# A change to a kernel

A Trainium2 kernel in raw Bass. Each change is traced through the code before it is run; then its result is given, and at the end why.

## The inputs

From the reference program:

~~~python
kernel_name = 'mk_audio_tower_d2_tok_audfeat1024_r4_a8d014'
~~~

The reference program's inputs, by name, type and shape:

~~~text
x: float32 [64, 32, 125]
L0_tok_W: float32 [256, 512]
L0_attn_W_qkv: float32 [256, 4096]
L0_attn_W_out: float32 [2048, 256]
L0_ffn_router_w: float32 [256, 8]
L0_ffn_w1: float32 [8, 256, 704]
L0_ffn_v1: float32 [8, 256, 704]
L0_ffn_w2: float32 [8, 704, 256]
L0_ffn_bias: float32 [256]
L1_attn_w_attn: float32 [256, 768]
L1_attn_b_attn: float32 [768]
L1_attn_la_attn: float32 [256, 16]
L1_attn_lb_attn: float32 [16, 768]
L1_attn_w_proj: float32 [256, 256]
L1_attn_b_proj: float32 [256]
L1_attn_la_proj: float32 [256, 16]
L1_attn_lb_proj: float32 [16, 256]
L1_attn_kv_scale: float32 []
L1_attn_kv_zero_point: float32 []
L1_ffn_W1: float32 [1024, 256]
L1_ffn_b1: float32 [1024]
L1_ffn_W2: float32 [256, 1024]
L1_ffn_b2: float32 [256]
~~~

## The kernel

This version passes the check below. Parts that the changes do not touch are left out, as marked.

~~~python
from contextlib import ExitStack
import concourse.bass as bass
from concourse import mybir
F32 = mybir.dt.float32
BF16 = mybir.dt.bfloat16
I32 = mybir.dt.int32
U32 = mybir.dt.uint32
ALU = mybir.AluOpType
ACT = mybir.ActivationFunctionType
AX = mybir.AxisListType
RMAX = bass.bass_isa.ReduceOp.max
P = 128
B, S, D = 64, 15, 256
T = B * S
NC = 2
TC = T // NC
GRP = 4 * S
# ... lines 18 to 20 left out
NT = T // 120
DK = D // P
# ... lines 23 to 25 left out
NE, F = 8, 704
# ... lines 27 to 29 left out
MAGIC = 1.5 * 2.0 ** 23
TOPK = 2
NH1, HD1 = 16, 16
NU = NT // 2
LORA, LORA_SCALE = 16, 2.0
H1 = 1024
HM = H1 // P
HALF = P // 2
NHALF = (TOPK * T) // HALF + NE
NSLOT = NHALF // 2
FH = F // 2
TT = 120
# ... lines 42 to 44 left out
def build(nc, a, out):
    ctx = ExitStack()
    with ctx:
        def sb(name, shape, dt=F32):
            return ctx.enter_context(nc.sbuf_tensor(name, shape, dt))
        def sem(name):
            return ctx.enter_context(nc.semaphore(name))
        ps = ctx.enter_context(nc.psum_tensor("ps", [P, 8, 512], F32))
# ... lines 53 to 56 left out
        ident = sb("ident", [P, P])
# ... lines 58 to 63 left out
        arena = sb("arena", [P, 12352])
        def cut(n0, n):
            return arena[:, n0:n0 + n]
# ... lines 67 to 84 left out
        ys = nc.dram_tensor("ys", (TOPK * T + NSLOT * P, D), F32, kind="Internal").ap()
# ... lines 86 to 90 left out
        y_sb = cut(6016, 512).rearrange("p (b d) -> p b d", b=2)
        y_got = cut(6528, 4096).rearrange("p (n t d) -> p n t d", n=TOPK, t=NT)
        up_b = cut(6528, DK * 2 * F).rearrange("p (k n) -> p k n", k=DK)
        down_b = hn_flat[:, 0:6 * D]
        def small(n0, n, rows=TT):
# ... lines 96 to 116 left out
        row_work = cut(5760, 2 * NSLOT).rearrange("p (n s) -> p n s", n=2)
        left = small(1206, 64).rearrange("p (t e) -> p t e", t=NT)
        row_hot = cut(3072, TOPK * NT * P // 2).bitcast(BF16).rearrange("p (i r) -> p i r", i=TOPK * NT)
        tile_hot = cut(4608, TOPK * NT * 5 * NSLOT // 2).bitcast(BF16).rearrange("p (i w s) -> p i w s", i=TOPK * NT, w=5)
# ... lines 121 to 127 stand in the diff
        expert_of = sb("expert_of", [1, NHALF], I32)
        router = sb("router", [P, DK, NE])
        ROUTE_COLS = TT + NE + NE * NE + NHALF + TOPK * NT + P
        route_const = cut(7808, ROUTE_COLS)[0:TT]
        dump_row = cut(7808 + ROUTE_COLS, NSLOT)
        before = route_const[:, 0:TT]
# ... lines 134 to 137 left out
        choice_no = half_no[:, 0:TOPK * NT]
        token_no = route_const[:, TT + NE + 64 + NHALF:TT + NE + 64 + NHALF + 1]
        row_no = route_const[:, TT + NE + 64 + NHALF + 16:ROUTE_COLS]
        ones = sb("ones", [TT, TT], BF16)
# ... lines 142 to 152 stand in the diff
        q1 = lay(0, 4096).rearrange("p (f s m) -> p f s m", f=DK, s=B)
        q1_sets = lay(0, 4096).rearrange("p (f s r q) -> p f s r q", f=DK, s=B, r=2)
        k1 = lay(4096, 7680).rearrange("p (j f t) -> p j f t", j=4, f=DK)
# ... lines 156 to 161 stand in the diff
        blocks1_parts = [lay(25856, 2048), cut(7680, 2048)]
        blocks1 = [part.rearrange("p (i m) -> p i m", i=16) for part in blocks1_parts]
        blocks1_rows = [part.rearrange("p (n k) -> p n k", k=GP) for part in blocks1_parts]
        oT1 = cut(512, 1920).rearrange("p (f t) -> p f t", f=DK)
        w_up = lay(28160, 2048)
        w_down = lay(30208, 2048)
        w_up_q = lay(32256, 1024).bitcast(BF16).rearrange("p (k n) -> p k n", k=DK)
        w_down_q = lay(33280, 1024).bitcast(BF16).rearrange("p (k n) -> p k n", k=HM)
# ... lines 170 to 177 stand in the diff
        hid_q = lay(12864, 3840).bitcast(BF16).rearrange("p (m t) -> p m t", m=HM)
        x_m = lay(18048, 1920).rearrange("p (k t) -> p k t", k=DK)
        out_sb = lay(20000, 1920).rearrange("p (k t) -> p k t", k=DK)
        tok_in, x_late_in = [sem(f"tok_in{k}") for k in range(KT_TOK // 2)], sem("x_late_in")
        pe_in, ident_in, mask0_in = sem("pe_in"), sem("ident_in"), sem("mask0_in")
        wqkv_in, wout_in, expert_in = sem("wqkv_in"), sem("wout_in"), sem("expert_in")
# ... lines 184 to 197 left out
        route_in, route_const_in, rows_stored = sem("route_in"), sem("route_const_in"), sem("rows_stored")
        logits_done, rows_turned, rows_copied = sem("logits_done"), sem("rows_turned"), sem("rows_copied")
# ... lines 200 to 205 left out
        x_loaded, y_stored = ([sem(f"{name}{b}") for b in range(2)] for name in ("x_loaded", "y_stored"))
        x_turned, x_copied = sem("x_turned"), sem("x_copied")
        up_done, gelu_done, hid_set = sem("up_done"), sem("gelu_done"), sem("hid_set")
        hid_turned, hidT_a, hidT_b = sem("hid_turned"), sem("hidT_a"), sem("hidT_b")
        down_done, y_copied = sem("down_done"), sem("y_copied")
        up_staged, down_staged = sem("up_staged"), sem("down_staged")
        got = [sem(f"got{c}") for c in range(NC)]
# ... lines 213 to 218 stand in the diff
            sem("proj1_done"), sem("qk1_copied"), sem("k1_step"), sem("k1_set"))
        v1_done, v1_biased, v1_step, v1_copied = sem("v1_done"), sem("v1_biased"), sem("v1_step"), sem("v1_copied")
        inv_set = sem("inv_set")
# ... lines 222 to 235 left out
        y_mixed, y_turned, h_moe = sem("y_mixed"), sem("y_turned"), sem("h_moe")
# ... lines 237 to 242 left out
        def bank(b, n=TC):
            return ps[:, b, 0:n]
# ... lines 245 to 257 left out
        def keep_warm(pe, n, b=7):
            for _ in range(n):
                pe.matmul(bank(b, P), mean_w[:, :], mean_w[:, :], start=True, stop=True)
# ... lines 261 to 309 left out
        def _(sp):
# ... lines 311 to 316 left out
            sp.dma_start(ident[:, :], a["identity"]).then_inc(ident_in, 16)
            sp.dma_start(mask0, a["mask0"]).then_inc(mask0_in, 16)
            sp.dma_start(w_out, a["w_out"][0]).then_inc(wout_in, 16)
# ... lines 320 to 325 stand in the diff
            def next_weights(i):
                sp.wait_ge(qk_done, 6 * i)
                sp.dma_start(w_qkv, a["w_qkv"][i]).then_inc(wqkv_in, 16)
            next_weights(1)
            sp.dma_start(experts[:, 1, :], a["experts"][1]).then_inc(expert_in, 16)
            with sp.Fori(2, NPAIR) as i:
# ... lines 332 to 335 left out
                sp.dma_start(experts[:, i, :], a["experts"][i]).then_inc(expert_in, 16)
            next_out_weights(NPAIR - 1)
# ... lines 338 to 357 stand in the diff
                    sp.dma_start(y_got[0:TT, n, 4 * c:4 * c + 4, :],
                                 ys[r0:r0 + TC, :].rearrange("(t p) d -> p t d", p=TT)).then_inc(got[c], 16)
            sp.wait_ge(down_done, NSLOT)
# ... lines 361 to 363 left out
            for c in range(NC):
                for m in range(DK):
                    sp.wait_ge(final[c], m + 1)
                    sp.dma_start(out[:, m, c * TC:(c + 1) * TC], out_sb[:, m, c * TC:(c + 1) * TC]).then_inc(out_done, 16)
            sp.wait_ge(out_done, 16 * NC * DK)
        @block.tensor
        def _(pe):
# ... lines 371 to 524 left out
            pe.matmul(pos, ones[:, :], chosen[:, NT, :].unsqueeze(1).broadcast_to([TT, NT + 1, NE]),
                      start=True, stop=False, skip_group_check=True)
            for t in range(NT):
                pe.matmul(pos[:, t + 1:NT + 1, :], ones[:, :],
                          chosen[:, t, :].unsqueeze(1).broadcast_to([TT, NT - t, NE]),
# ... lines 530 to 536 stand in the diff
                        pe.wait_ge(hot_set, i // NT + 1)
                    mm = pe.matmul(out, row_hot[0:TT, i, :],
                                   tile_hot[0:TT, i, columns, :].rearrange("p w s -> p (w s)"),
# ... lines 540 to 546 stand in the diff
            def turn_rows(u, b):
                pe.wait_ge(x_loaded[b], 16 * u + 16)
                for k in range(DK):
                    mm = pe.transpose(ps[:, 7, k * P:(k + 1) * P], x_in_sb[:, b, k * P:(k + 1) * P], ident[:, :])
                mm.then_inc(x_turned, 1)
            def up(t, b, e, banks, both=True):
                if both:
                    pe.wait_ge(up_staged, 2 * t + banks[0] // 2 + 1)
                for j in banks:
# ... lines 556 to 562 left out
                    mm.then_inc(up_done, 1)
# ... lines 564 to 576 left out
            def down(t, b, first=False, both=True):
# ... lines 578 to 592 left out
                mm.then_inc(down_done, 1)
# ... lines 594 to 605 left out
                if at > 0:
                    down(t - 1, 1 - b, at == 1)
# ... lines 608 to 613 stand in the diff
                expert_tile(u, 0)
                expert_tile(u, 1)
# ... lines 616 to 638 stand in the diff
            ln_pe_var(pe, 2, 0)
            keep_warm(pe, 4, 0)
# ... lines 641 to 652 left out
            def values1(c):
# ... lines 654 to 656 left out
                for t in range(4 * c, 4 * c + 4):
                    for k in range(DK):
                        mm = pe.matmul(ps[:, value_bank(t // 2), (t % 2) * D:(t % 2 + 1) * D],
                                       hn[:, k, 2 * t:2 * t + 2, :], w_att[:, k, 2 * D:3 * D],
                                       start=(k == 0), stop=(k == DK - 1))
                    if t % 2:
                        mm.then_inc(v1_done, 1)
# ... lines 664 to 670 stand in the diff
                pe.wait_ge(k1_half, c + 1)
                pe.wait_ge(k1_set, c + 1)
                pe.matmul(bank(u).rearrange("p (n k) -> p n k", k=S), ident_b[:, :],
                          mask1_b.unsqueeze(1).broadcast_to([P, 2 * NH1, S]), start=True, stop=False,
                          skip_group_check=True)
                for g in range(4):
                    for f in range(DK):
                        for i in range(4):
                            seq = (4 * u + g) * 4 + i
                            at = (g * DK + f) * GRP
                            mm = pe.matmul(ps[32 * i:32 * i + 32, u, at:at + GRP].rearrange("p (j k) -> p j k", j=4),
                                           q1[:, f, seq, :], k1[:, :, f, seq * S:(seq + 1) * S], start=False, stop=True,
                                           skip_group_check=True)
# ... lines 684 to 789 left out
        def _(act):
# ... lines 791 to 797 left out
            def copy_qk(i, c, first, banks):
                for n in range(3):
# ... lines 800 to 804 left out
                    else:
                        act.activation(qT[:, c * GC:(c + 1) * GC, n - 1, 0:GRP],
                                       bank(banks[n]).rearrange("p (g q) -> p g q", g=GC), ACT.Copy,
                                       scale=HD0 ** -0.5).then_inc(qk_copied, 1)
# ... lines 809 to 819 left out
            def copy_values(i, first):
# ... lines 821 to 823 left out
                for half in range(2):
                    for r in range(2):
                        ins = act.activation(
# ... lines 827 to 855 left out
            def copy_rows(c):
                for n in range(2 * c, 2 * c + 2):
                    act.wait_ge(rows_turned, n + 1)
                    act.activation(hn_rows[0:TT, 2 * n:2 * n + 2, :], ps[0:TT, n, :], ACT.Copy).then_inc(rows_copied, 1)
            ln_act_square(act, 1, 0)
            ln_act_sqrt(act, 1, 0)
            ln_act_square(act, 1, 1)
# ... lines 863 to 868 stand in the diff
            copy_rows(1)
            def copy_x(t, b):
                act.wait_ge(x_turned, t + 1)
                act.activation(x_T[:, b, :, :], bank(7, D), ACT.Copy).then_inc(x_copied, 1)
            def stage_down(t, at=2):
                e = act.value_load(expert_of[0:1, bass.ds(2 * t + 1, 1)], min_val=0, max_val=NE - 1)
                if at > 1:
                    act.wait_ge(down_done, t)
                act.activation(down_b, experts[:, e, W2_AT:W2_AT + 6 * D], ACT.Copy).then_inc(down_staged, 1)
            def expert_tile(t, b, at=2):
                for j in range(2):
                    act.wait_ge(up_done, 4 * t + j + 1)
                    act.activation(hid[:, b, j * FH:(j + 1) * FH], bank(j, FH), ACT.Gelu).then_inc(gelu_done, 1)
# ... lines 882 to 884 left out
                if at != 3:
                    copy_x(t + 1, 1 - b)
# ... lines 887 to 892 stand in the diff
            expert_tile(0, 0, at=0)
            expert_tile(1, 1, at=1)
            with act.Fori(1, NSLOT // 2) as u:
                expert_tile(2 * u, 0)
                expert_tile(2 * u + 1, 1)
# ... lines 898 to 903 stand in the diff
                ln_act_sqrt(act, 2, c)
            def copy_k1(c):
                for i in range(2):
                    act.wait_ge(proj1_done, 4 * c + i + 1)
                    act.activation(kq[:, c, i, :], bank(i if c == 0 else 5 + 2 * i), ACT.Relu,
                                   bias=b_k[:, i:i + 1], scale=inv_scale).then_inc(qk1_copied, 1)
            def copy_q1(c):
                if c == 0:
                    act.wait_ge(lay_zeroed, 1)
                for i in range(2):
# ... lines 914 to 922 stand in the diff
                act.activation(k1[:, 3, :, c * TC:(c + 1) * TC], kq[:, c, :, :], ACT.Copy,
# ... lines 924 to 930 stand in the diff
                            v1B[64 * r:64 * r + 64, GC * c + half:GC * (c + 1):2, :, HD1 * r:HD1 * (r + 1)],
                            v1[64 * half:64 * half + 64, 4 * c:4 * c + 4, :]
                            .rearrange("p t (n r d) -> p t n r d", r=2, d=HD1)[:, :, :, r, :], ACT.Identity,
                            bias=minus_zero[64 * half:64 * half + 64])
# ... lines 935 to 938 left out
            def copy_probs1(u):
                for n in range(4) if u < NU - 1 else (0, 2):
# ... lines 941 to 943 left out
                    act.activation(pT1_banks[:, u % 2, n, :], ps[:, turn_bank(u, n), :], ACT.Copy).then_inc(pt1_copied, 1)
            def copy_out1(u):
                act.wait_ge(pv1_done, u + 1)
                act.activation(oT1[:, :, u * 4 * GRP:(u + 1) * 4 * GRP],
# ... lines 948 to 954 stand in the diff
            copy_k1(1)
# ... lines 956 to 981 left out
            for c in range(NC):
                act.activation(x_m[:, :, c * TC:(c + 1) * TC], hn_dense[:, :, c * TC:(c + 1) * TC], ACT.Copy,
                               bias=MAGIC, scale=q_stat[:, 28:29]).then_inc(x_rounded, 1)
            for m in range(HM):
                act.wait_ge(up1_done, m + 1)
                act.activation(hid1[:, m, :].rearrange("p (c t) -> p c t", c=NC),
                               ps[:, 2 * (m % 4):2 * (m % 4) + 2, 0:TC], ACT.Gelu, bias=b_up[:, m:m + 1],
                               scale=q_stat[:, 20:21]).then_inc(hid1_set, 1)
            act.wait_ge(hid_inv, 1)
            for n in range(HM):
                c, m = n // 4, n % 4 * 2
                part = hid1[:, m:m + 2, c * TC:(c + 1) * TC]
# ... lines 994 to 1000 left out
        def _(dve):
# ... lines 1002 to 1017 left out
            def rows(c):
# ... lines 1019 to 1104 left out
            for n in range(TOPK):
                rest = left if n else prob
# ... lines 1107 to 1138 left out
            for n in range(TOPK):
                dve.tensor_tensor(row_hot[0:TT, n * NT:(n + 1) * NT, :], over(slot_row[:, n * NT:(n + 1) * NT], 2, [TT, NT, P]),
                                  over(row_no, 1, [TT, NT, P]), ALU.is_equal).then_inc(hot_set, 1)
# ... lines 1142 to 1155 left out
            for w in range(3):
                i = dve.tensor_tensor(tile_hot[0:TT, :, 2 + w, :], tile_is[0:TT], over(gate_parts[:, w, :], 2, hot), ALU.mult)
            i.then_inc(gate_hot_set, 1)
            step(dve.tensor_scalar(empty, number, 0.0, None, ALU.is_equal))
# ... lines 1160 to 1166 stand in the diff
                                             ALU.add, ALU.add).then_inc(h_moe, 1)
            def gate_values(t, b):
                for j in range(2):
                    dve.wait_ge(gelu_done, 2 * t + j + 1)
                    dve.wait_ge(up_done, 4 * t + j + 3)
                    part = hid[:, b, j * FH:(j + 1) * FH]
                    dve.tensor_tensor(part, bank(2 + j, FH), part, ALU.mult).then_inc(hid_set, 1)
            def copy_turned(t, b):
                dve.wait_ge(hid_turned, 2 * t + 2)
                dve.tensor_copy(hid_T[:, b, 4, :], ps[:, 5, 0:P])
                dve.tensor_copy(hid_T[0:F - 5 * P, b, 5, :], ps[0:F - 5 * P, 5, P:2 * P]).then_inc(hidT_b, 1)
            def copy_y(u, b, first=False):
                dve.wait_ge(down_done, 2 * u + b + 1)
                if not first:
                    dve.wait_ge(y_stored[b], 16 * u)
                dve.tensor_scalar(y_sb[:, b, :], bank(6, D), slot_gate[:, bass.ds(2 * u + b, 1)], None, ALU.mult)\
                    .then_inc(y_copied, 1)
            def stage_up(t, part, e, first=False):
                if not first:
                    dve.wait_ge(up_done, 4 * t - 2 + 2 * part)
                dve.tensor_copy(up_b[:, :, part * F:(part + 1) * F],
                                experts[:, e, 0:DK * 2 * F].rearrange("p (k n) -> p k n", k=DK)
                                [:, :, part * F:(part + 1) * F]).then_inc(up_staged, 1)
            def second_expert(t):
                return dve.value_load(expert_of[0:1, bass.ds(2 * t + 1, 1)], min_val=0, max_val=NE - 1)
            def expert_tile(u, b, at=2):
# ... lines 1193 to 1198 left out
                gate_values(t, b)
                if at != 3:
# ... lines 1201 to 1206 stand in the diff
            e = second_expert(0)
            for part in range(2):
                stage_up(0, part, e, first=True)
            dve.wait_ge(gates_turned, 1)
            dve.memset(hid_T[HALF:P, :, 5, :], 0.0)
            dve.tensor_copy(slot_gate[:, :], ps[:, 5, 0:NSLOT]).then_inc(gates_set, 1)
            for n in range(1, 3):
                dve.wait_ge(gates_set, n)
                dve.tensor_tensor(slot_gate[:, :], slot_gate[:, :], ps[:, 5, n * NSLOT:(n + 1) * NSLOT],
# ... lines 1216 to 1254 stand in the diff
                ln_dve_invert(dve, 2, c)
                ln_dve_scale(dve, 2, c)
            def keys1(c):
                part = kq[:, c, :, :]
                dve.wait_ge(qk1_copied, 4 * c + 2)
                dve.tensor_scalar(part, part, 255.0, MAGIC, ALU.min, ALU.add).then_inc(k1_step, 1)
                dve.wait_ge(k1_step, 2 * c + 1)
                dve.tensor_scalar(part, part, MAGIC, kv_zero, ALU.subtract, ALU.subtract).then_inc(k1_step, 1)
                dve.wait_ge(k1_step, 2 * c + 2)
                for j in range(3):
                    ins = dve.tensor_scalar(k1[:, j, :, c * TC:(c + 1) * TC], part, quarter[:, j:j + 1], None, ALU.mult)
                ins.then_inc(k1_half, 1)
            def bias_values1(c):
                for n in range(2 * c, 2 * c + 2):
                    dve.wait_ge(v1_done, n + 1)
                    dve.scalar_tensor_tensor(v1[:, 2 * n:2 * n + 2, :],
                                             ps[:, value_bank(n), :].rearrange("p (t n) -> p t n", t=2), inv_scale,
                                             b_v_levels.unsqueeze(1).broadcast_to([P, 2, D]),
                                             ALU.mult, ALU.add).then_inc(v1_biased, 1)
            def values1(c):
                part = v1[:, 4 * c:4 * c + 4, :]
# ... lines 1276 to 1278 left out
                dve.tensor_scalar(part, part, MAGIC + 255.0, MAGIC, ALU.min, ALU.subtract).then_inc(v1_step, 1)
            def stats1(u, n):
                return stat1[:, u, n, :].unsqueeze(2).broadcast_to([P, 2 * NH1, S])
            def less_max1(u):
                rows = sc1[:, u, :, :]
# ... lines 1284 to 1287 left out
                dve.tensor_tensor(rows, scored, stats1(u, 0), ALU.subtract).then_inc(s1_less, 1)
            def sums1(u):
                dve.wait_ge(exp1_done, u + 1)
                dve.tensor_reduce(stat1[:, u, 1, :], sc1[:, u, :, :], AX.X, ALU.add).then_inc(sum1_done, 1)
                dve.wait_ge(sum1_done, u + 1)
                dve.reciprocal(stat1[:, u, 2, :], stat1[:, u, 1, :]).then_inc(rec1_done, 1)
            def place_probs1(u):
                dve.wait_ge(t1_done, 4 * u - 4)
                dve.wait_ge(rec1_done, u + 1)
                for i in range(place_split(u)):
                    rows = slice(32 * i, 32 * i + 32)
# ... lines 1299 to 1305 stand in the diff
            dve.wait_ge(b_v_set, 1)
            less_max1(0)
# ... lines 1308 to 1328 left out
            def add_out1(c):
                for m in range(DK):
                    dve.wait_ge(out1_done, 2 * c + m + 1)
                    part = h[:, m, c * TC:(c + 1) * TC]
# ... lines 1333 to 1386 left out
            for c in range(NC):
                part = x_q[:, :, c * TC:(c + 1) * TC]
# ... lines 1389 to 1403 left out
            def clip_low(n):
                c, m = n // 4, n % 4 * 2
                dve.wait_ge(hid_rounded, n + 1)
                dve.tensor_scalar(hid_q[:, m:m + 2, c * TC:(c + 1) * TC], hid1[:, m:m + 2, c * TC:(c + 1) * TC],
                                  MAGIC, q_stat[:, 54:55], ALU.subtract, ALU.max).then_inc(hid_clipped, 1)
            def clip_high(n):
                c, m = n // 4, n % 4 * 2
                part = hid_q[:, m:m + 2, c * TC:(c + 1) * TC]
                dve.wait_ge(hid_clipped, n + 1)
                dve.tensor_scalar(part, part, q_stat[:, 55:56], None, ALU.min).then_inc(hid_q_set, 1)
# ... lines 1414 to 1419 left out
            for m in range(DK):
                dve.wait_ge(down1_done, DK + m + 1)
                dve.scalar_tensor_tensor(out_sb[:, m, TC:T], bank(2 + m), q_stat[:, 21:22], h[:, m, TC:T],
                                         ALU.mult, ALU.add).then_inc(final[1], 1)
# ... lines 1424 to 1429 stand in the diff
            pool.memset(qT[:, :, :, GRP:GP], 0.0).then_inc(q_zeroed, 1)
            pool.wait_ge(hn_set, 2)
            pool.memset(sc[:, :, :, :, GRP:GP], 0.0).then_inc(blocks_zeroed, 1)
            def normalise(i, c):
                n = 2 * i + c
                pool.wait_ge(rec_done, n + 1)
                part = sc[:, c, :, :, 0:GRP].rearrange("p g r k -> p (g r) k")
                pool.tensor_tensor(part, part, stat0[:, c, 2, :].unsqueeze(2).broadcast_to([P, 2 * GC, GRP]),
                                   ALU.mult).then_inc(prob_set, 1)
# ... lines 1439 to 1441 left out
            def load_rows(t):
                pool.indirect_dma_start(
                    out=x_in_sb[:, t % 2, :], out_offset=None, in_=hs,
                    in_offset=bass.IndirectOffsetOnAxis(ap=row_in[:, t:t + 1], axis=0)).then_inc(x_loaded[t % 2], 16)
            def store_rows(t):
                pool.wait_ge(y_copied, t + 1)
                pool.indirect_dma_start(
                    out=ys, out_offset=bass.IndirectOffsetOnAxis(ap=row_out[:, t:t + 1], axis=0),
                    in_=y_sb[:, t % 2, :], in_offset=None).then_inc(y_stored[t % 2], 16)
            pool.wait_ge(route_const_in, 32)
            pool.tensor_copy(before_b, before).then_inc(before_set, 1)
            pool.wait_ge(rows_stored, 16 * NC)
            pool.wait_ge(rows_in_set, 1)
# ... lines 1455 to 1479 stand in the diff
                    ins = pool.tensor_tensor(blocks1_rows[u % 2][rows, :, S * i:S * i + S], sc1[rows, u, :, :],
                                             stat1[rows, u, 2, :].unsqueeze(2).broadcast_to([32, 2 * NH1, S]), ALU.mult)
                ins.then_inc(prob1_low, 1)
# ... lines 1483 to 1488 left out
            for c in range(NC):
                pool.wait_ge(ln_xc_set, 2 * 3 + c + 1)
                for m in range(DK):
                    part = h[:, m, c * TC:(c + 1) * TC]
                    pool.tensor_scalar(part, part, b_down[:, m:m + 1], None, ALU.add).then_inc(h_biased, 1)
# ... lines 1494 to 1497 left out
            for m in range(DK):
                pool.wait_ge(out_scaled, m + 1)
                part = out_sb[:, m, 0:TC]
# ... lines 1501 to 1521 left out
def layer1_masks():
    import numpy as np
# ... lines 1524 to 1530 stand in the diff
    from concourse.bass_utils import run_bass_kernel_spmd as run
    v = {k: np.asarray(x) for k, x in inputs.items()}
# ... lines 1533 to 1536 left out
    arrays = {
# ... lines 1538 to 1557 left out
    row = np.concatenate([NE - r8, (r8[None, :] <= r8[:, None]).ravel(),
                          np.arange(NHALF)]).astype(np.float32)
    arrays["route_const"] = np.concatenate([
        (r120[:, None] < r120[None, :]).astype(np.float32), np.tile(row, (TT, 1)),
# ... lines 1562 to 1567 stand in the diff
                                     v["L1_attn_lb_proj"]], axis=1)
    arrays["small1"] = np.concatenate([
        v["L1_attn_b_attn"][0:2 * D].reshape(4, P).T, v["L1_attn_b_proj"].reshape(DK, P).T,
# ... lines 1571 to 1587 left out
    got = r.results[0]["out_dram"]
    return got.transpose(2, 1, 0).reshape(B, S, D)
~~~

## The check

Each version is built for the chip and then run in the instruction-level simulator with its race detector on. The run must end, and the outputs must be finite and agree with the reference within bounds. A version can fail by a data race, a semaphore race, a deadlock, NaN or inf, wrong values, a read of memory that it has not written, or a refusal by the build. The simulator fills memory that was never written with NaN and refuses most reads of bytes that still belong to an earlier tile.

## Change 1, to the kernel above

~~~diff
--- before.py
+++ after.py
@@ -121,7 +121,12 @@
         tile_is = cut(5376, TOPK * NT * NSLOT // 2).bitcast(BF16).rearrange("p (i s) -> p i s", i=TOPK * NT)
         gate_parts = cut(5632, 24).bitcast(BF16).rearrange("p (w i) -> p w i", w=3)[0:TT]
         gate_left = cut(5664, 16)[0:TT]
-        before_b = cut(10880, TT // 2).bitcast(BF16)[0:TT]
+        before_b = cut(10400, TT // 2).bitcast(BF16)[0:TT]
+        last_hot = sb("last_hot", [P, 2, T], BF16)
+        zeros = sb("zeros", [P, D])
+        token_row = cut(9344, T)
+        y_parts = [cut(2048, 384).bitcast(BF16).rearrange("p (w d) -> p w d", w=3),
+                   cut(3400, 384).bitcast(BF16).rearrange("p (w d) -> p w d", w=3)]
         row_in = sb("row_in", [P, NSLOT], U32)
         row_out = sb("row_out", [P, NSLOT], U32)
         slot_gate = sb("slot_gate", [P, NSLOT])
@@ -142,11 +147,14 @@
         moe_bias = sb("moe_bias", [P, DK])
         w_att = cut(10624, 1536).rearrange("p (k n) -> p k n", k=DK)
         w_proj = cut(0, 512).rearrange("p (k n) -> p k n", k=DK)
-        lora_att_a, lora_att_b = arena[0:LORA, 512:768], arena[0:LORA, 768:1536]
-        lora_proj_a, lora_proj_b = arena[0:LORA, 1536:1792], arena[0:LORA, 1792:2048]
-        small1 = cut(12160, 37)
+        w_proj_raw = cut(9856, 512).rearrange("p (k n) -> p k n", k=DK)
+        lora = cut(8256, 1536)[0:LORA]
+        lora_att_a, lora_att_b = lora[:, 0:256], lora[:, 256:1024]
+        lora_proj_a, lora_proj_b = lora[:, 1024:1280], lora[:, 1280:1536]
+        small1 = cut(12160, 39)
         b_qk, b_proj, b_up, b_down = small1[:, 0:4], small1[:, 4:6], small1[:, 6:14], small1[:, 14:16]
         kv_scale, kv_zero, quarter, mask1 = small1[:, 16:17], small1[:, 17:18], small1[:, 18:22], small1[:, 22:37]
+        half = small1[:, 37:39]
         wide = experts[:, :, :].rearrange("p e n -> p (e n)")
         def lay(n0, n):
             return wide[:, n0:n0 + n]
@@ -156,6 +164,7 @@
         kq = lay(11776, 1920).rearrange("p (c f t) -> p c f t", c=NC, f=DK)
         v1 = lay(13696, 2048).rearrange("p (t n) -> p t n", t=NT)
         v1B = lay(15744, 4096).rearrange("p (g n d) -> p g n d", g=NG, n=NH1 // 2)
+        v1B_flat = lay(15744, 4096)
         sc1 = lay(19840, 1920).rearrange("p (u n k) -> p u n k", u=NU, k=S)
         pT1 = lay(21760, 4096).rearrange("p (b i s r q) -> p b i s r q", b=2, i=16, s=4, r=2)
         pT1_banks = lay(21760, 4096).rearrange("p (b n m) -> p b n m", b=2, n=4)
@@ -170,8 +179,8 @@
         stat1 = cut(2432, 384).rearrange("p (u s n) -> p u s n", u=NU, s=3)
         q_stat = lay(34496, 64)
         b_v, b_v_levels = cut(2816, 256), cut(3072, 256)
-        inv_scale, q_scale, minus_zero = cut(3328, 1), cut(3329, 1), cut(3330, 1)
-        b_q, b_k = cut(3331, 2), cut(3333, 2)
+        inv_scale, minus_zero, q_scale = cut(3328, 1), cut(3330, 1), cut(3344, 2)
+        b_q, b_k = cut(3346, 4).rearrange("p (f r) -> p f r", f=DK), cut(3333, 2)
         mask1_b = cut(3336, 8).bitcast(BF16)[:, 0:S]
         hid1 = lay(4096, 7680).rearrange("p (m t) -> p m t", m=HM)
         x_q = lay(11904, 960).bitcast(BF16).rearrange("p (k t) -> p k t", k=DK)
@@ -213,6 +222,10 @@
         att1_in, small1_in, bv_in, ffn1_in = sem("att1_in"), sem("small1_in"), sem("bv_in"), sem("ffn1_in")
         lora_done, lora_added, lay_zeroed = sem("lora_done"), sem("lora_added"), sem("lay_zeroed")
         late_zeroed = sem("late_zeroed")
+        zeros_set, ys_zeroed, token_in, last_hot_set = (
+            sem("zeros_set"), sem("ys_zeroed"), sem("token_in"), sem("last_hot_set"))
+        y_left = sem("y_left")
+        y_split, lora_scaled, v_zeroed = sem("y_split"), sem("lora_scaled"), sem("v_zeroed")
         b_v_set, mask1_set, ident_b_set, pt1_copied_late = (
             sem("b_v_set"), sem("mask1_set"), sem("ident_b_set"), sem("pt1_copied_late"))
         proj1_done, qk1_copied, k1_step, k1_set = (
@@ -320,6 +333,9 @@
             sp.dma_start(router[:, :, :], a["router"]).then_inc(route_in, 16)
             sp.dma_start(moe_bias[:, :], a["moe_bias"]).then_inc(route_in, 16)
             sp.dma_start(experts[:, 0, :], a["experts"][0]).then_inc(expert_in, 16)
+            sp.wait_ge(zeros_set, 1)
+            sp.dma_start(ys[0:TOPK * T, :].rearrange("(t p) d -> p t d", p=TT),
+                         zeros[0:TT, :].unsqueeze(1).broadcast_to([TT, TOPK * NT, D])).then_inc(ys_zeroed, 16)
             def next_out_weights(i):
                 sp.wait_ge(wo_done, 4 * i)
                 sp.dma_start(w_out, a["w_out"][i]).then_inc(wout_in, 16)
@@ -338,20 +354,20 @@
             sp.wait_ge(wo_done, 4 * NPAIR)
             sp.dma_start(route_const, a["route_const"]).then_inc(route_const_in, 16)
             sp.dma_start(dump_row, a["dump_row"]).then_inc(route_const_in, 16)
+            sp.dma_start(lora, a["lora"]).then_inc(att1_in, 16)
+            sp.dma_start(w_att, a["w_att"]).then_inc(att1_in, 16)
+            sp.dma_start(cut(9856, 512), a["w_proj"]).then_inc(att1_in, 16)
             for c in range(NC):
                 sp.wait_ge(rows_copied, 2 * (c + 1))
                 sp.dma_start(hs[c * TC:(c + 1) * TC, :].rearrange("(t p) d -> p t d", p=TT),
                              hn_rows[0:TT, 4 * c:4 * c + 4, :]).then_inc(rows_stored, 16)
-            sp.wait_ge(expert_in, 16 * NE)
+            sp.wait_ge(lora_added, 6)
+            sp.dma_start(token_row, a["token_row"]).then_inc(token_in, 16)
+            sp.dma_start(small1, a["small1"]).then_inc(small1_in, 16)
+            sp.wait_ge(last_hot_set, 2)
+            sp.wait_ge(up_done, 4 * (NSLOT - 1))
             for b in range(2):
-                sp.wait_ge(x_loaded[b], 16)
-            sp.wait_ge(rows_stored, 16 * NC)
-            sp.dma_start(w_att, a["w_att"]).then_inc(att1_in, 16)
-            sp.dma_start(cut(0, 512), a["w_proj"]).then_inc(att1_in, 16)
-            sp.dma_start(arena[0:LORA, 512:2048], a["lora"]).then_inc(att1_in, 16)
-            sp.dma_start(small1, a["small1"]).then_inc(small1_in, 16)
-            for b in range(2):
-                sp.wait_ge(y_stored[b], 16 * ((NSLOT + 1 - b) // 2))
+                sp.wait_ge(y_stored[b], 16 * ((NSLOT - 1 - b) // 2))
             for c in range(NC):
                 for n in range(TOPK):
                     r0 = n * T + c * TC
@@ -530,7 +546,22 @@
                           start=False, stop=False, skip_group_check=True)
             mm = pe.matmul(pos, before_b, chosen, start=False, stop=True, skip_group_check=True)
             mm.then_inc(count_done, 1)
-            keep_warm(pe, 14)
+            pe.wait_ge(att1_in, 48)
+            pe.wait_ge(lora_scaled, 2)
+            pe.wait_ge(rows_copied, 4)
+            def fold_att(k, n):
+                pe.matmul(ps[:, 2 * k + n, 0:384], ident[:, :], w_att[:, k, n * 384:(n + 1) * 384],
+                          start=True, stop=False)
+                pe.matmul(ps[:, 2 * k + n, 0:384], lora_att_a[:, k * P:(k + 1) * P],
+                          lora_att_b[:, n * 384:(n + 1) * 384], start=False, stop=True).then_inc(lora_done, 1)
+            def fold_proj(k):
+                pe.matmul(ps[:, 4, k * D:(k + 1) * D], ident[:, :], w_proj_raw[:, k, :], start=True, stop=False)
+                pe.matmul(ps[:, 4, k * D:(k + 1) * D], lora_proj_a[:, k * P:(k + 1) * P], lora_proj_b,
+                          start=False, stop=True).then_inc(lora_done, 1)
+            fold_att(0, 0)
+            fold_att(0, 1)
+            fold_att(1, 0)
+            keep_warm(pe, 2)
             def to_slots(columns, out):
                 for i in range(TOPK * NT):
                     if i % NT == 0:
@@ -540,7 +571,9 @@
                                    start=(i == 0), stop=(i == TOPK * NT - 1))
                 return mm
             to_slots(slice(0, 2), ps[:, 6, 0:2 * NSLOT]).then_inc(turned_to_slots, 1)
-            keep_warm(pe, 8)
+            fold_att(1, 1)
+            fold_proj(0)
+            fold_proj(1)
             pe.wait_ge(gate_hot_set, 1)
             to_slots(slice(2, 5), ps[:, 5, 0:3 * NSLOT]).then_inc(gates_turned, 1)
             keep_warm(pe, 10)
@@ -608,6 +641,7 @@
             pe.wait_ge(experts_set, 1)
             pe.wait_ge(expert_in, 16 * NE)
             turn_rows(0, 0)
+            pe.wait_ge(lora_added, 6)
             expert_tile(0, 0, at=0)
             expert_tile(0, 1, at=1)
             with pe.Fori(1, NSLOT // 2) as u:
@@ -616,23 +650,23 @@
             expert_tile(NSLOT // 2, 0, at=3)
             turn_hidden(NSLOT - 1, 0)
             down(NSLOT - 1, 0, both=False)
-            pe.wait_ge(att1_in, 48)
-            for k in range(DK):
-                for n in range(2):
-                    pe.matmul(ps[:, 2 * k + n, 0:384], lora_att_a[:, k * P:(k + 1) * P],
-                              lora_att_b[:, n * 384:(n + 1) * 384], start=True, stop=True)
-                mm = pe.matmul(bank(4 + k, D), lora_proj_a[:, k * P:(k + 1) * P], lora_proj_b, start=True, stop=True)
-            mm.then_inc(lora_done, 1)
-            keep_warm(pe, 16)
-            pe.wait_ge(lora_added, 1)
-            for t in range(NT):
-                if t == 4:
-                    keep_warm(pe, 8)
-                pe.wait_ge(y_mixed, t + 1)
+            def add_rows(c):
+                pe.wait_ge(y_mixed, 4 * c + 4)
+                pe.wait_ge(hid_set, 2 * NSLOT)
                 for m in range(DK):
-                    mm = pe.transpose(ps[:, 2 * (t // 4) + m, (t % 4) * TT:(t % 4 + 1) * TT],
-                                      y_got[0:TT, 0, t, m * P:(m + 1) * P], ident[0:TT, 0:TT])
+                    for t in range(4 * c, 4 * c + 4):
+                        pe.matmul(ps[:, 2 * c + m, (t % 4) * TT:(t % 4 + 1) * TT], y_got[0:TT, 0, t, m * P:(m + 1) * P],
+                                  ident[0:TT, 0:TT], start=True, stop=False, skip_group_check=True)
+                for n, rows in enumerate((P, HALF)):
+                    for w in range(3):
+                        pe.wait_ge(y_split, 3 * n + w + 1)
+                        for m in range(DK):
+                            mm = pe.matmul(bank(2 * c + m), y_parts[n][0:rows, w, m * P:(m + 1) * P],
+                                           last_hot[0:rows, n, c * TC:(c + 1) * TC], start=False,
+                                           stop=(n == 1 and w == 2), skip_group_check=True)
                 mm.then_inc(y_turned, 1)
+            for c in range(NC):
+                add_rows(c)
             for c in range(NC):
                 ln_pe(pe, 2, c, h_after_moe)
             keep_warm(pe, 4, 0)
@@ -664,7 +698,7 @@
             def scores1(u):
                 c = u // 2
                 if u == 0:
-                    pe.wait_ge(lay_zeroed, 3)
+                    pe.wait_ge(lay_zeroed, 5)
                     pe.wait_ge(mask1_set, 1)
                     pe.wait_ge(ident_b_set, 1)
                 pe.wait_ge(qk1_copied, 4 * c + 4)
@@ -863,6 +897,9 @@
             ln_act_sqrt(act, 1, 1)
             load_table(act, ACT.Exp)
             copy_rows(0)
+            act.wait_ge(att1_in, 48)
+            act.activation(lora_att_a, lora_att_a, ACT.Copy, scale=LORA_SCALE).then_inc(lora_scaled, 1)
+            act.activation(lora_proj_a, lora_proj_a, ACT.Copy, scale=LORA_SCALE).then_inc(lora_scaled, 1)
             act.wait_ge(route_step, LOGITS_LESS)
             act.activation(prob, prob, ACT.Exp).then_inc(route_exp, 1)
             load_table(act, ACT.Gelu)
@@ -887,6 +924,14 @@
             def copy_hidden(t, b):
                 act.wait_ge(hid_turned, 2 * t + 1)
                 act.activation(hid_T[:, b, 0:4, :], ps[:, 4, :], ACT.Copy).then_inc(hidT_a, 1)
+            for i in range(4):
+                k, n = i // 2, i % 2
+                act.wait_ge(lora_done, i + 1)
+                act.activation(w_att[:, k, n * 384:(n + 1) * 384], ps[:, i, 0:384], ACT.Copy).then_inc(lora_added, 1)
+            act.wait_ge(rows_stored, 16 * NC)
+            for k in range(DK):
+                act.wait_ge(lora_done, 6)
+                act.activation(w_proj[:, k, :], ps[:, 4, k * D:(k + 1) * D], ACT.Copy).then_inc(lora_added, 1)
             act.wait_ge(experts_set, 1)
             act.wait_ge(expert_in, 16 * NE)
             copy_x(0, 0)
@@ -898,6 +943,10 @@
             expert_tile(NSLOT - 1, 0, at=3)
             copy_hidden(NSLOT - 1, 0)
             load_table(act, ACT.Sqrt)
+            act.wait_ge(down_done, NSLOT)
+            for n in range(4):
+                act.activation(v1B_flat[:, n * 1024:(n + 1) * 1024].rearrange("p (r d) -> p r d", d=D),
+                               zeros[:, :].unsqueeze(1).broadcast_to([P, 4, D]), ACT.Copy).then_inc(v_zeroed, 1)
             for c in range(NC):
                 ln_act_square(act, 2, c)
             for c in range(NC):
@@ -914,9 +963,8 @@
                     act.wait_ge(proj1_done, 4 * c + i + 3)
                     src = bank(2 + i if c == 0 else 5 + 2 * i).rearrange("p (s q) -> p s q", q=S)
                     for r in range(2):
-                        half = slice(64 * r, 64 * r + 64)
-                        ins = act.activation(q1_sets[half, i, 32 * c:32 * c + 32, r, 0:S], src[half], ACT.Identity,
-                                             bias=b_q[half, i:i + 1], scale=q_scale[half])
+                        ins = act.activation(q1_sets[:, i, 32 * c:32 * c + 32, r, 0:S], src, ACT.Identity,
+                                             bias=b_q[:, i, r:r + 1], scale=q_scale[:, r:r + 1])
                     ins.then_inc(qk1_copied, 1)
             def part_keys1(c):
                 act.wait_ge(k1_step, 2 * c + 2)
@@ -924,7 +972,7 @@
                                scale=quarter[:, 3:4]).then_inc(k1_set, 1)
             def copy_values1(c):
                 act.wait_ge(v1_step, 2 * c + 2)
-                act.wait_ge(lay_zeroed, 2)
+                act.wait_ge(v_zeroed, 4)
                 for half in range(2):
                     for r in range(2):
                         i = act.activation(
@@ -948,7 +996,7 @@
                                bank(6 + u % 2).rearrange("p (f t) -> p f t", f=DK), ACT.Copy,
                                scale=kv_scale).then_inc(ot1_copied, 1)
             load_table(act, ACT.Exp)
-            act.wait_ge(inv_set, 5)
+            act.wait_ge(inv_set, 6)
             copy_k1(0)
             copy_q1(0)
             part_keys1(0)
@@ -1160,7 +1208,7 @@
             step(dve.tensor_tensor(empty, empty, dump_row, ALU.mult))
             dve.scalar_tensor_tensor(row_out[:, :], number, -1.0, empty, ALU.add, ALU.add).then_inc(rows_out_set, 1)
             def add_moe(c):
-                dve.wait_ge(y_turned, 4 * c + 4)
+                dve.wait_ge(y_turned, c + 1)
                 for m in range(DK):
                     part = h[:, m, c * TC:(c + 1) * TC]
                     dve.scalar_tensor_tensor(part, bank(2 * c + m), moe_bias[:, m:m + 1], part,
@@ -1201,6 +1249,7 @@
                     stage_up(t + 1, 1, e)
                 if at > 0:
                     copy_y(u + b - 1, 1 - b, at == 1)
+            dve.wait_ge(lora_done, 6)
             dve.wait_ge(experts_set, 1)
             dve.wait_ge(rows_out_set, 1)
             dve.wait_ge(expert_in, 16 * NE)
@@ -1216,39 +1265,54 @@
                                   ALU.add).then_inc(gates_set, 1)
             dve.wait_ge(gates_set, 3)
             expert_tile(0, 0, at=0)
+            dve.wait_ge(token_in, 16)
+            for n in range(2):
+                t = NSLOT - 2 + n
+                dve.tensor_scalar(last_hot[:, n, :], token_row, row_work[:, 0, t:t + 1], None, ALU.is_equal)\
+                    .then_inc(last_hot_set, 1)
             expert_tile(0, 1, at=1)
             expert_tile(1, 0, at=1)
             expert_tile(1, 1)
             with dve.Fori(2, NSLOT // 2) as u:
                 expert_tile(u, 0)
                 expert_tile(u, 1)
+            def split_y(n, b):
+                rest, parts = y_sb[:, b, :], y_parts[n]
+                dve.wait_ge(x_turned, NSLOT)
+                dve.wait_ge(hid_turned, 2 * NSLOT - 2 + 2 * n)
+                dve.wait_ge(y_copied, NSLOT - 1 + n)
+                dve.tensor_copy(parts[:, 0, :], rest).then_inc(y_split, 1)
+                dve.wait_ge(y_split, 3 * n + 1)
+                dve.tensor_tensor(rest, rest, parts[:, 0, :], ALU.subtract).then_inc(y_left, 1)
+                dve.wait_ge(y_left, 2 * n + 1)
+                dve.tensor_copy(parts[:, 1, :], rest).then_inc(y_split, 1)
+                dve.wait_ge(y_split, 3 * n + 2)
+                dve.tensor_tensor(parts[:, 2, :], rest, parts[:, 1, :], ALU.subtract).then_inc(y_split, 1)
+            def mix(c):
+                dve.wait_ge(got[c], 16 * TOPK)
+                for t in range(4 * c, 4 * c + 4):
+                    row = y_got[0:TT, 0, t, :]
+                    dve.tensor_tensor(row, row, y_got[0:TT, 1, t, :], ALU.add).then_inc(y_mixed, 1)
             expert_tile(NSLOT // 2, 0, at=3)
+            split_y(0, 1)
             copy_turned(NSLOT - 1, 0)
+            mix(0)
             copy_y(NSLOT // 2, 0)
-            dve.wait_ge(lora_done, 1)
-            for k in range(DK):
-                for n in range(2):
-                    part = w_att[:, k, n * 384:(n + 1) * 384]
-                    dve.scalar_tensor_tensor(part, ps[:, 2 * k + n, 0:384], LORA_SCALE, part, ALU.mult, ALU.add)
-                i = dve.scalar_tensor_tensor(w_proj[:, k, :], bank(4 + k, D), LORA_SCALE, w_proj[:, k, :],
-                                             ALU.mult, ALU.add)
-            i.then_inc(lora_added, 1)
+            split_y(1, 0)
             dve.wait_ge(small1_in, 16)
             dve.wait_ge(down_done, NSLOT)
             dve.memset(hn[:, :, :, GRP:GP], 0.0)
+            mix(1)
             dve.reciprocal(inv_scale, kv_scale).then_inc(inv_set, 1)
-            dve.tensor_scalar(q_scale, kv_scale, HD1 ** -0.5, None, ALU.mult).then_inc(inv_set, 1)
+            dve.tensor_scalar(q_scale, half, kv_scale, HD1 ** -0.5, ALU.mult, ALU.mult).then_inc(inv_set, 1)
             dve.tensor_scalar(minus_zero, kv_zero, -1.0, None, ALU.mult).then_inc(inv_set, 1)
             dve.wait_ge(inv_set, 3)
-            dve.tensor_scalar(b_q, b_qk[:, 0:2], q_scale, None, ALU.mult).then_inc(inv_set, 1)
+            for f in range(DK):
+                dve.tensor_scalar(b_q[:, f, :], q_scale, b_qk[:, f:f + 1], None, ALU.mult).then_inc(inv_set, 1)
             dve.tensor_scalar(b_k, b_qk[:, 2:4], inv_scale, kv_zero, ALU.mult, ALU.add).then_inc(inv_set, 1)
             dve.tensor_copy(mask1_b, mask1).then_inc(mask1_set, 1)
-            for t in range(NT):
-                dve.wait_ge(got[t // 4], 16 * TOPK)
-                row = y_got[0:TT, 0, t, :]
-                dve.tensor_tensor(row, row, y_got[0:TT, 1, t, :], ALU.add).then_inc(y_mixed, 1)
-                if t % 4 == 3:
-                    add_moe(t // 4)
+            for c in range(NC):
+                add_moe(c)
             for c in range(NC):
                 ln_dve_center(dve, 2, c, h_after_moe)
             for c in range(NC):
@@ -1299,7 +1363,7 @@
                     ins = dve.tensor_tensor(blocks1_rows[u % 2][rows, :, S * i:S * i + S], sc1[rows, u, :, :],
                                             stats1(u, 2)[rows], ALU.mult)
                 ins.then_inc(prob1_set, 1)
-            dve.wait_ge(inv_set, 5)
+            dve.wait_ge(inv_set, 6)
             keys1(0)
             dve.wait_ge(bv_in, 16)
             dve.tensor_scalar(b_v_levels, b_v, inv_scale, kv_zero, ALU.mult, ALU.add).then_inc(b_v_set, 1)
@@ -1424,6 +1488,7 @@
         @block.gpsimd
         def _(pool):
             pool.memset(ones[:, :], 1.0).then_inc(ones_set, 1)
+            pool.memset(zeros[:, :], 0.0).then_inc(zeros_set, 1)
             pool.wait_ge(ident_in, 16)
             pool.tensor_copy(ident_b[:, :], ident[:, :]).then_inc(ident_b_set, 1)
             pool.wait_ge(tok_done, DK * NC)
@@ -1455,25 +1520,25 @@
             load_rows(0)
             load_rows(1)
             pool.wait_ge(rows_out_set, 1)
+            pool.wait_ge(ys_zeroed, 16)
             for t in range(2, NSLOT):
                 pool.wait_ge(x_turned, t - 1)
                 load_rows(t)
                 if t > 2:
                     store_rows(t - 3)
             store_rows(NSLOT - 3)
-            store_rows(NSLOT - 2)
-            store_rows(NSLOT - 1)
             pool.wait_ge(down_done, NSLOT)
-            pool.memset(q1, 0.0).then_inc(lay_zeroed, 1)
-            pool.memset(v1B, 0.0).then_inc(lay_zeroed, 1)
-            pool.memset(blocks1[0], 0.0).then_inc(lay_zeroed, 1)
-            pool.wait_ge(y_turned, NT)
-            pool.memset(blocks1[1], 0.0).then_inc(late_zeroed, 1)
+            pool.memset(q1_sets[:, :, :, :, S:16], 0.0).then_inc(lay_zeroed, 1)
+            for n in range(4):
+                pool.memset(blocks1_parts[0][:, n * 512:(n + 1) * 512], 0.0).then_inc(lay_zeroed, 1)
+            pool.wait_ge(y_turned, NC)
+            for n in range(4):
+                pool.memset(blocks1_parts[1][:, n * 512:(n + 1) * 512], 0.0).then_inc(late_zeroed, 1)
             def place_probs1(u):
                 if u > 1:
                     pool.wait_ge(t1_done, 4 * u - 4)
                 else:
-                    pool.wait_ge(late_zeroed, 1)
+                    pool.wait_ge(late_zeroed, 4)
                 pool.wait_ge(rec1_done, u + 1)
                 for i in range(place_split(u), 4):
                     rows = slice(32 * i, 32 * i + 32)
@@ -1524,7 +1589,9 @@
     q, k = np.arange(P) % 16, np.arange(S)
     m = np.where(q[:, None] >= k[None, :], np.float32(0), np.float32(-1e30)).astype(np.float32)
     of4 = (np.arange(P) // HD1) % 4
-    return np.concatenate([(of4[:, None] == np.arange(4)[None, :]).astype(np.float32), m], axis=1)
+    of2 = np.arange(P) // HALF
+    return np.concatenate([(of4[:, None] == np.arange(4)[None, :]).astype(np.float32), m,
+                           (of2[:, None] == np.arange(2)[None, :]).astype(np.float32)], axis=1)
 def kernel(**inputs):
     import numpy as np
     import concourse.bacc as bacc
@@ -1562,6 +1629,7 @@
         (1 + TT * np.arange(TOPK * NT)[None, :] + r120[:, None]).astype(np.float32),
         np.tile(np.arange(P, dtype=np.float32), (TT, 1))], axis=1)
     arrays["dump_row"] = (1 + TOPK * T + P * np.arange(NSLOT)[None, :] + np.arange(P)[:, None]).astype(np.float32)
+    arrays["token_row"] = np.tile(np.arange(T, dtype=np.float32), (P, 1))
     arrays["w_att"] = v["L1_attn_w_attn"].reshape(DK, P, 3 * D).transpose(1, 0, 2)
     arrays["w_proj"] = v["L1_attn_w_proj"].reshape(DK, P, D).transpose(1, 0, 2).reshape(P, DK * D)
     arrays["lora"] = np.concatenate([v["L1_attn_la_attn"].T, v["L1_attn_lb_attn"], v["L1_attn_la_proj"].T,
~~~

### Trace

1. The hunks, in order:
- `before_b` moves to arena 10400..10460. New are `last_hot`, `zeros`, `token_row` (9344..10304) and `y_parts` (2048..2432 and 3400..3784).
- `w_proj_raw` sits at 9856..10368, `lora` at 8256..9792, and `small1` grows to 39 columns with `half`.
- `v1B_flat` is added, and `q_scale` and `b_q` are re-cut at 3344..3350.
- New semaphores: `zeros_set, ys_zeroed, token_in, last_hot_set, y_left, y_split, lora_scaled, v_zeroed`.
- SP zeroes `ys`, loads the LoRA operands early, and waits on fewer stores.
- PE folds LoRA in PSUM banks 0 to 4 before the experts. `add_rows` replaces the transposes.
- `scores1` waits `lay_zeroed` 5.
- ACT scales the LoRA operands `lora_att_a` and `lora_proj_a`, copies the LoRA results and zeroes `v1B`. `copy_q1` and `inv_set` 6 change.
- DVE: `last_hot`, `split_y`, `mix`, and `add_moe` on `y_turned` c+1.
- Pool: `zeros`, 17 stores instead of 19, split memsets.
- Host: the mask gains 2 columns, and `token_row` is added.

2. Constants: T=960, TC=480, NT=8, NHALF=1920/64+8=38, NSLOT=19, FH=352. The `up_b` range is 6528..9344 and `y_got` is 6528..10624.

3. LoRA fold. Does anything overwrite the operands before use? `lora` overlaps `up_b`. DVE issues `dve.wait_ge(lora_done, 6)` before `stage_up(0, ...)`, and PE posts six increments, four `fold_att` and two `fold_proj`. `token_row` overlaps `lora` and `w_proj_raw`, and SP waits `lora_added` 6 (four `w_att` pieces plus two `w_proj` pieces), which follows `lora_done` 6. Banks: the folds use 0,1,2, then 3, then 4 twice. ACT reads bank i after `lora_done` i+1, and bank 4 only after 6. PE waits `lora_added` 6 before `expert_tile(0, 0, at=0)`. The bank of `pos` lies in lines left out, so its separation from banks 0 to 2 is not shown. In-bank accumulation: each group opens with `start=True` and closes before the next `start` in that bank, which suits the Trainium skill's PSUM page, where a `first_mm` clears bits and not data.

4. Can the early waits form a cycle? ACT reaches `act.wait_ge(att1_in, 48)` after `copy_rows(0)`, and SP issues those three loads before it waits on `rows_copied`. PE's `rows_copied` 4 needs ACT's `copy_rows(1)`, which follows `route_step`, fed by logits that PE issued earlier. ACT's `rows_stored` 32 needs only SP's stores. No cycle.

5. `ys` zeroing. Pool's second memset posts `zeros_set`, SP writes 16x120 rows, and Pool waits `ys_zeroed` 16 before any store. The loop t=2..18 stores 0..15, then `store_rows(16)`: b=0 gets nine and b=1 gets eight. SP waits 16*(18//2)=144 and 16*(17//2)=128. These agree.

6. `y_got` load against `up_b`. SP waits `up_done` 72, which the `stage_up` of tile 18 part 1 also waits for (4*18-2+2=72). Could the DMA race that copy? SP also waits for the store of tile 16, whose `copy_y` is issued after that `stage_up` in `expert_tile(8, 1)` on DVE. The skill's tensor page calls VectorE strict FIFO. That orders it. Whether PE still reads `up_b` in the last tile lies in lines left out; `both=False` and the row count `HALF` point to no.

7. `last_hot`. It reads `row_work` at 5760..5798 between tiles 0 and 1, after `token_in` 16. SP sends `token_row` without depending on the experts, so the wait is met. It posts `last_hot_set` twice, and SP waits 2. What `row_work[:, 0, t]` holds lies in lines left out.

8. `split_y`, by hand. The increments in one call are: first `tensor_copy` -> `y_split` +1; `tensor_tensor(rest, rest, parts[:, 0, :], ...)` -> `y_left` +1; second `tensor_copy` -> `y_split` +1; last `tensor_tensor` -> `y_split` +1. So each call adds 3 to `y_split` and 1 to `y_left`.
Call `split_y(0, 1)`: waits `y_copied` 18 (tile 17 copied in `expert_tile(9, 0, at=3)`), `y_split` 1, `y_left` 2*0+1=1, `y_split` 2. All are met. After it `y_split`=3 and `y_left`=1.
Call `split_y(1, 0)`: waits `hid_turned` 38 and `y_copied` 19, both met. It copies (`y_split`=4), waits 3*1+1=4, subtracts (`y_left`=2), then issues `dve.wait_ge(y_left, 2 * n + 1)`, which asks for 3.

9. Does any other line raise `y_left`? The semaphore is created by this diff, and the only `then_inc(y_left, 1)` in it is the one in `split_y`. Lines left out are untouched by the change and cannot name it. `split_y` is called exactly twice, outside any `Fori`. The total is 2, so the wait for 3 can never be met.

10. What hangs behind it? DVE stops before `y_split` 5 and 6. PE's `add_rows(0)` waits `y_split` up to 6, so `y_turned` stays 0. `mix(1)`, `add_moe` and everything after them on DVE never issue. Pool stops at `y_turned` 2, and SP waits for ever on `final[c]`. The stop happens on every input and schedule.

11. Remaining places, briefly. `lay_zeroed` 5 is 1 plus four memsets, and `late_zeroed` 4 and `v_zeroed` 4 match. `inv_set` is three, plus two for `b_q`, plus `b_k`: 6. `y_mixed` 4c+4 matches `mix`. `copy_q1` over all rows with `q_scale[:, r:r+1]` zeroes the other half, so zeroing only `S:16` suffices.

12. Weighing. The bank of `pos` and the contents of `row_work` stay unseen and give no shown fault. The `y_left` count of 2 against a wait for 3 is certain and is reached before any later access of layer 1. The forecast is a run that never ends.

Verdict before the run: it deadlocks (chance of passing: 3 in 100).

### Result

The version deadlocked.

~~~text
DeadlockException: Deadlock detected!
simulate(): machine quiescent with 25 timeline(s) still parked — deadlock:
  core 0 I-136: parked on SemWait { wait: SyncWait { sync_type: semaphore, id: 249, ant_name: Some("final0"), wait_mode: sem_ge_imm, wait_value: Some(1), wait_reg: None }, receive_overhead_ns: 0 }
  core 0 I-1721: parked on SemWait { wait: SyncWait { sync_type: semaphore, id: 194, ant_name: Some("y_split"), wait_mode: sem_ge_imm, wait_value: Some(5), wait_reg: None }, receive_overhead_ns: 29 }
  core 0 I-2784: parked on SemWait { wait: SyncWait { sync_type: semaphore, id: 117, ant_name: Some("ln_xc_set"), wait_mode: sem_ge_imm, wait_value: Some(5), wait_reg: None }, receive_overhead_ns: 8 }
[cut]
~~~

## Trying a fix

Step 8 found it: PE's wait for `y_split` 5 and SP's for `final0` 1 are victims of DVE's wait for `y_left` 3 (not in the cut message). One increment per call calls for `n + 1`. Separately, repeated `start=True` in `add_rows` clears bits of finished columns; one whole-bank opener will do instead.

~~~diff
--- before.py
+++ after.py
@@ -654,15 +654,16 @@
                 pe.wait_ge(y_mixed, 4 * c + 4)
                 pe.wait_ge(hid_set, 2 * NSLOT)
-                for m in range(DK):
-                    for t in range(4 * c, 4 * c + 4):
-                        pe.matmul(ps[:, 2 * c + m, (t % 4) * TT:(t % 4 + 1) * TT], y_got[0:TT, 0, t, m * P:(m + 1) * P],
-                                  ident[0:TT, 0:TT], start=True, stop=False, skip_group_check=True)
                 for n, rows in enumerate((P, HALF)):
                     for w in range(3):
                         pe.wait_ge(y_split, 3 * n + w + 1)
                         for m in range(DK):
-                            mm = pe.matmul(bank(2 * c + m), y_parts[n][0:rows, w, m * P:(m + 1) * P],
-                                           last_hot[0:rows, n, c * TC:(c + 1) * TC], start=False,
-                                           stop=(n == 1 and w == 2), skip_group_check=True)
+                            pe.matmul(bank(2 * c + m), y_parts[n][0:rows, w, m * P:(m + 1) * P],
+                                      last_hot[0:rows, n, c * TC:(c + 1) * TC], start=(n == 0 and w == 0),
+                                      stop=False, skip_group_check=True)
+                for m in range(DK):
+                    for t in range(4 * c, 4 * c + 4):
+                        mm = pe.matmul(ps[:, 2 * c + m, (t % 4) * TT:(t % 4 + 1) * TT],
+                                       y_got[0:TT, 0, t, m * P:(m + 1) * P], ident[0:TT, 0:TT],
+                                       start=False, stop=(t == 4 * c + 3), skip_group_check=True)
                 mm.then_inc(y_turned, 1)
             for c in range(NC):
@@ -1285,5 +1286,5 @@
                 dve.wait_ge(y_split, 3 * n + 1)
                 dve.tensor_tensor(rest, rest, parts[:, 0, :], ALU.subtract).then_inc(y_left, 1)
-                dve.wait_ge(y_left, 2 * n + 1)
+                dve.wait_ge(y_left, n + 1)
                 dve.tensor_copy(parts[:, 1, :], rest).then_inc(y_split, 1)
                 dve.wait_ge(y_split, 3 * n + 2)
~~~

The waits become 1 and 2, which the two calls supply. In each bank the first `y_parts` product now opens all 480 columns, and every later product adds to it; the old order would have let `start=False` overwrite three of four `y_got` blocks. The sum's order changes only by rounding. What remains open is left-out code: the meaning of `row_work`, and any wait that still counts one `late_zeroed` memset. Passing is likelier than not. Chance of passing: 77 in 100.

The patched version passed the check.

The run confirms that the patched version ends with right values; it was not run on a chip. The `y_left` edit cures the deadlock. The new order in `add_rows` was not run alone, so the need for it is unproven by a run. It gives up an overlap: the `y_got` products of `add_rows(0)` now wait for all six `y_split` increments. The forecast's `late_zeroed` worry was a guess at left-out lines. No printed line shows another place to mend.

## Why change 1 failed

The rule is arithmetic from the code: a wait above the total of all increments never ends. `n + 1` is delivered in both calls and still orders the subtract before the next copy. A chip would hang as well, since the count lies in the program. Before the change there was no `split_y` and no `y_left`, so nothing waited on such a count.

The second fault follows from the Trainium skill's PSUM page: a matmul that opens a group clears the bits of its whole bank, in the quadrants it writes, and a later matmul without that flag overwrites where the bit is clear. The last of four 120-column openers leaves only its own columns marked, so the first `y_parts` product replaces the other 360. Before the change these banks received transposes and nothing was added to them in PSUM, so the cleared bits did no harm.

The trace in hindsight. The forecast was right, and steps 8 and 9 decided it. Step 12's "before any later access of layer 1" is too broad, since ACT's `v1B_flat` clears and Pool's first memsets wait on `down_done` and do not depend on the second `y_left` wait.

A second fault was missed: step 11 checks only the `y_mixed` count of `add_rows`, not its `start` flags. The deadlock stopped the run before that fault could show, and the patched version mended both at once, so its effect alone was not run.

Steps 3, 6 and 7 rest partly on left-out lines (`pos`, the last tile's reads, `row_work`). The deadlock does not settle them, though the patched version keeps those lines unchanged and passed the check.

To carry over. When a helper with computed wait values is called more than once, total each semaphore's increments per call and compare the running sum with the wait of every call; two semaphores in one helper may grow at different rates, here 3 and 1.
